# A change to a kernel

A Trainium2 kernel in raw Bass. Each change is traced through the code before it is run; then its result is given, and at the end why.

## The inputs

From the reference program:

~~~python
kernel_name = 'mk_seq_preln_d1_jaxref_r4_d5dede'
_drawn_inputs = setup_inputs
def setup_inputs(seed: int=0):
    np.random.seed(seed)
    _w = jnp.asarray
    def _L0_attn_setup():
        import math
        import jax, jax.numpy as jnp
        import numpy as np
        D_MODEL = 256
        N_HEADS = 16
        HEAD_DIM = D_MODEL // N_HEADS
        B, L = (1, 1024)
        def _slopes(n_heads):
            ratio = 2.0 ** (-8.0 / n_heads)
            return jnp.asarray([ratio ** (i + 1) for i in range(n_heads)], dtype=jnp.float32)
        key = jax.random.key(seed)
        ks = jax.random.split(key, 5)
        scale = 1.0 / math.sqrt(D_MODEL)
        return {'x': jax.random.normal(ks[0], (B, L, D_MODEL), dtype=jnp.float32), 'q_w': jax.random.normal(ks[1], (D_MODEL, D_MODEL), dtype=jnp.float32) * scale, 'k_w': jax.random.normal(ks[2], (D_MODEL, D_MODEL), dtype=jnp.float32) * scale, 'v_w': jax.random.normal(ks[3], (D_MODEL, D_MODEL), dtype=jnp.float32) * scale, 'o_w': jax.random.normal(ks[4], (D_MODEL, D_MODEL), dtype=jnp.float32) * scale}
    _L0_attn_in = _L0_attn_setup()
    def _L0_ffn_setup():
        import jax, jax.numpy as jnp
        import numpy as np
        B, S, D, F, E = (8, 256, 256, 1024, 8)
        EPS = 1e-05
        key = jax.random.key(seed)
        ks = jax.random.split(key, 4)
        s = 0.02
        return {'input_features': jax.random.normal(ks[0], (B, S, D), jnp.float32), 'centroids': jax.random.normal(ks[1], (E, D), jnp.float32) * 0.1, 'ln_g': jnp.ones((E, D), jnp.float32), 'ln_b': jnp.zeros((E, D), jnp.float32), 'w1': jax.random.normal(ks[2], (E, D, F), jnp.float32) * s, 'b1': jnp.zeros((E, F), jnp.float32), 'w2': jax.random.normal(ks[3], (E, F, D), jnp.float32) * s, 'b2': jnp.zeros((E, D), jnp.float32)}
    _L0_ffn_in = _L0_ffn_setup()
    _d = {'L0_attn_x': _L0_attn_in['x'], 'L0_attn_q_w': _L0_attn_in['q_w'], 'L0_attn_k_w': _L0_attn_in['k_w'], 'L0_attn_v_w': _L0_attn_in['v_w'], 'L0_attn_o_w': _L0_attn_in['o_w'], 'L0_ffn_centroids': _L0_ffn_in['centroids'], 'L0_ffn_ln_g': _L0_ffn_in['ln_g'], 'L0_ffn_ln_b': _L0_ffn_in['ln_b'], 'L0_ffn_w1': _L0_ffn_in['w1'], 'L0_ffn_b1': _L0_ffn_in['b1'], 'L0_ffn_w2': _L0_ffn_in['w2'], 'L0_ffn_b2': _L0_ffn_in['b2']}
    _x0 = _d['L0_attn_x']
    _d['L0_attn_x'] = jax.random.normal(jax.random.fold_in(jax.random.key(seed), 1), (4, 1024, 256), dtype=_x0.dtype)
    del _x0
    return _d
def setup_inputs(seed=0):
    import zlib
    import numpy as np
    out = dict(_drawn_inputs(seed))
    spreads = {'L0_ffn_ln_g': (1.0, 0.6),
     'L0_ffn_ln_b': (0.0, 0.8),
     'L0_ffn_b1': (0.0, 0.41),
     'L0_ffn_b2': (0.0, 0.1)}
    factors = {}
    for name, (base, spread) in spreads.items():
        noise = np.random.default_rng([zlib.crc32(name.encode()), seed]).standard_normal(out[name].shape)
        drawn = base * np.exp(spread * noise) if base else spread * noise
        out[name] = jnp.asarray(drawn.astype(out[name].dtype))
    for name, factor in factors.items():
        out[name] = (out[name] * factor).astype(out[name].dtype)
    return out
~~~

## The kernel

This version passes the check below. Parts that the changes do not touch are left out, as marked.

~~~python
from contextlib import ExitStack
import concourse.bass as bass
from concourse import mybir
P = 128
B, L, D = 4, 1024, 256
H, HD = 16, 16
G = 4
HG = H // G
NG = B * G
KT = L // P
HALF = L // 2
F, E = 1024, 8
DC, FC = D // P, F // P
TOK = B * L
T = TOK // P
CH = TOK // HALF
TC = HALF // P
# ... lines 18 to 21 left out
PK = 2 * D + 1
# ... lines 23 to 25 left out
UNROLL = 3
KS, KE = 99, 102
# ... lines 28 to 33 left out
STEPS = [(0, k) for k in range(4)] + [(1, k) for k in range(8)]
NS = len(STEPS)
CHUNKS = [(3, 0), (1, 0), (2, 0), (0, 0),
          (6, 1), (5, 1), (7, 0), (7, 1), (6, 0), (5, 0), (4, 0), (4, 1)]
def first_col(s):
    half, kt = STEPS[s]
    return max(kt * P - half * HALF, 0)
# ... lines 41 to 46 left out
def first_group(j):
    return G + 2 * j
def chunk_in(n, stage):
    j, odd = divmod(n - G - stage, 2)
    return j if not odd and 0 <= j < CH - 2 else None
def ring_jobs():
    yield "maxima", 0, 0
    for n in range(NG):
        one, two, three = (chunk_in(n, stage) for stage in range(3))
        is_last = n == NG - 1
        for s in range(NS):
            if not is_last:
                for h in range(HG):
# ... lines 60 to 62 left out
            if s == 1 and two is not None:
                yield "proj", two, 1
            if s == OUT_TURN[1] and n > 0:
                yield "out", n - 1, 1
            if s == 5 and three is not None:
                yield "rank", three, 0
            if s == 6 and not is_last:
                yield "maxima", n + 1, 0
            if s in (7, 9) and one is not None:
# ... lines 72 to 74 left out
            if s in (9, 10) and two is not None:
                yield "yt", two, s - 9
            if s == 10 and is_last:
                yield "at", CH - 2, 0
            if s == 11:
                if one is not None:
                    yield "proj", one, 0
                if two is not None:
                    yield "aff", two, 0
                if is_last:
# ... lines 85 to 101 left out
def ring_table():
    banks, before, had = {}, {}, {}
    tail = None
    for i, job in enumerate(ring_jobs()):
        if job == ("proj", CH - 2, 0):
            tail = i
        if tail is None:
            banks[job] = RING[i % 3]
        else:
            banks[job] = TAIL_RING[(i - tail + 3) % 7]
        before[job] = had.get(banks[job], ("exp", 0, 0))
        had[banks[job]] = job
    return banks, before
RING_BANK, RING_BEFORE = ring_table()
def score_bank(n, s, h):
    if n == 0:
        return h % 2 if s < 3 else h
    return RING_BANK["chunk", n, (s, h)]
# ... lines 120 to 125 stand in the diff
                 ident, identh, before, later, mask, alibi, ones, tokens, consts, out):
    ctx = ExitStack()
    def sb(name, shape, dt):
        return ctx.enter_context(nc.sbuf_tensor(name, shape, dt))
    def sem(name):
        return ctx.enter_context(nc.semaphore(name))
    with ctx:
        qk_dram = nc.dram_tensor("qk_parts", [2, 3, B * D, L], BF16).ap()
        pk_dram = nc.dram_tensor("packed_tokens", [TOK, PK], F32).ap()
        list_dram = nc.dram_tensor("expert_lists", [LISTS, 1], I32).ap()
        identF = sb("identF", [P, P], F32)
        identB = sb("identB", [P, P], BF16)
        beforeB = sb("beforeB", [P, P], BF16)
        laterB = sb("laterB", [P, P], BF16)
        onesB = sb("onesB", [P, P], BF16)
        maskF = sb("maskF", [P, HALF], F32)
        wqkv = sb("wqkv", [P, 3, DC, D], F32)
        wos = sb("wos", [P, DC, D], F32)
# ... lines 144 to 148 left out
        b2r = sb("b2r", [P, E * D], F32)
        neg_half = sb("neg_half", [P, TC], F32)
        rec = sb("rec", [P, TC, HG], F32)
        mx = sb("mx", [P, 4, HG, TC], F32)
        nm = sb("nm", [P, 2, HG * TC], F32)
        mparts = sb("mparts", [P, 3, HG * TC], BF16)
        mrows = sb("mrows", [3 * HG * TC, 2, P], BF16)
# ... lines 156 to 169 left out
        mv = sb("mv", [P, 2, TC, 2], F32)
        var = sb("var", [P, 2, TC], F32)
        rstd = sb("rstd", [P, 2, TC], F32)
        small = sb("small", [P, 2, 6, TC], F32)
        ids_g = [sb(f"ids_g{u}", [P, 1], I32) for u in range(UNROLL)]
        ids_s = [sb(f"ids_s{u}", [P, 1], I32) for u in range(UNROLL)]
        alph = sb("alph", [P, UNROLL, 3], F32)
# ... lines 177 to 193 left out
        q_aug, k_aug, v_grp, probs = [], [], [], []
        for u in range(UNROLL):
            v, p0 = carve(p0, [2, HG, HALF], BF16)
            q_aug.append(v)
            v, p0 = carve(p0, [HG, L], BF16)
            k_aug.append(v)
        x_in, a0 = carve(p0, [2, TC, D])
        xn, a0 = carve(a0, [2, TC, D])
        xnT, a0 = carve(a0, [2, DC, HALF])
        p1 = p0
        for u in range(UNROLL):
            v, p1 = carve(p1, [HG, HALF])
            probs.append(v)
        assert a0 <= p1
        for u in range(UNROLL):
            v, p1 = carve(p1, [KT, HG, 32])
            v_grp.append(v)
        o_sb, p1 = carve(p1, [2, HALF])
        ao, c0 = carve(p1, [2, KT, D])
        parts, a0 = carve(p1, [2, 4, 3 * HALF], BF16)
        resid, a0 = carve(a0, [2, HALF])
        xr, c0 = carve(c0, [2, TC, D])
        aoT, c0 = carve(c0, [DC, HALF])
        ys, c0 = carve(c0, [TC, D])
        yT, c0 = carve(c0, [DC, HALF])
        pks, c0 = carve(c0, [2, TC, PK])
        w1s, w2_at = carve(0, [E, DC * F])
        w2s, d0 = carve(w2_at, [E, FC * D])
        gat, d0 = carve(d0, [UNROLL, PK])
        eT, d0 = carve(d0, [UNROLL, DC, P])
        hs, d0 = carve(d0, [F])
        hT, d0 = carve(d0, [FC, P])
        yo, d0 = carve(d0, [UNROLL, 2 * D])
        ps = ctx.enter_context(nc.psum_tensor("ps", [P, 8, HALF], F32))
# ... lines 228 to 231 left out
        fill = sem("fill")
# ... lines 233 to 243 left out
        resid_s = sem("resid_s")
        part2_s = sem("part2_s")
        part3_s = sem("part3_s")
        parts_out = [sem(f"parts_out{f}") for f in range(2)]
        v_ready = sem("v_ready")
        v_sb = sem("v_sb")
        aug_in = [sem(f"aug_in{u}") for u in range(UNROLL)]
        vg_s = sem("vg_s")
        s_ready = sem("s_ready")
        max_s = sem("max_s")
        comb_s = sem("comb_s")
        mneg_s = sem("mneg_s")
        mparts_s = sem("mparts_s")
        mt_ready = sem("mt_ready")
        mt_sb = sem("mt_sb")
# ... lines 259 to 264 stand in the diff
        rec_s = sem("rec_s")
        ao_s = sem("ao_s")
        xr_in = [sem(f"xr_in{f}") for f in range(2)]
        w1_in, w2_in = sem("w1_in"), sem("w2_in")
        at_ready = sem("at_ready")
        at_sb = sem("at_sb")
        proj_ready = sem("proj_ready")
        x1_s = sem("x1_s")
        dve_chain, pool_chain = sem("dve_chain"), sem("pool_chain")
        stats_c, rstd_c, small_s = sem("stats_c"), sem("rstd_c"), sem("small_s")
        y_s = sem("y_s")
        pk_s = sem("pk_s")
        pick_chain, pick_s = sem("pick_chain"), sem("pick_s")
        yt_ready, yt_sb = sem("yt_ready"), sem("yt_sb")
        aff_ready, aff_sb = sem("aff_ready"), sem("aff_sb")
# ... lines 280 to 284 left out
        pk_out = [sem(f"pk_out{f}") for f in range(2)]
# ... lines 286 to 290 left out
        idg_in = [sem(f"idg_in{u}") for u in range(UNROLL)]
        ids_in = [sem(f"ids_in{u}") for u in range(UNROLL)]
        gat_in = [sem(f"gat_in{u}") for u in range(UNROLL)]
# ... lines 294 to 302 left out
        out_s = [sem(f"out_s{u}") for u in range(UNROLL)]
# ... lines 304 to 307 left out
        def after(eng, s, value):
            if not (isinstance(value, int) and value <= 0):
                eng.wait_ge(s, value)
        def wait_apart(eng, s, value):
            after(eng, s, value)
            if not isinstance(value, int):
                eng.sem_inc(apart, 1)
        def chunks_of(eng, body):
            body(0, 0, False)
            body(0, 1, False)
            with eng.Fori(1, B - 1) as b:
                body(b, 0, False)
                body(b, 1, False)
            body(B - 1, 0, False)
            body(B - 1, 1, True)
        def groups_of(body):
            for n in range(NG):
                body(n, n % UNROLL)
        def tiles_of(eng, body):
            for u in range(UNROLL):
                body(u, u, 0)
            with eng.Fori(1, TILES // UNROLL - 1) as it:
                for u in range(UNROLL):
# ... lines 331 to 356 stand in the diff
            def load_x(b, f):
                src = x_rows[bass.ds(b * L + f * HALF, HALF), :].rearrange("(t p) d -> p t d", p=P)
                sp.dma_start(x_in[:, f], src).then_inc(x_got[f], 16)
            load_x(0, 0)
            sp.dma_start(identF[:, :], ident).then_inc(weights_in, 16)
            for i, w in enumerate((wq, wk, wv)):
                sp.dma_start(wqkv[:, i], w.rearrange("(c p) n -> p c n", p=P)).then_inc(weights_in, 16)
            load_x(0, 1)
            for at, t in ((0, b1), (E * FC, ln_g), (E * (FC + DC), ln_b), (E * (FC + 2 * DC), cent)):
                rows = t.rearrange("e (c p) -> (e c) p", p=P)
                sp.dma_start(tabs[at:at + rows.shape[0], :], rows).then_inc(weights_in, 16)
            sp.dma_start(wos[:, :, :], wo.rearrange("(c p) n -> p c n", p=P)).then_inc(const_in, 16)
            sp.dma_start(identB[:, :], identh).then_inc(const_in, 16)
            sp.dma_start(beforeB[:, :], before).then_inc(const_in, 16)
            sp.dma_start(laterB[:, :], later).then_inc(const_in, 16)
# ... lines 372 to 375 left out
            sp.dma_start(b2r[:, :], b2row.broadcast_to([P, E * D])).then_inc(const_in, 16)
            for u in range(UNROLL):
                sp.dma_start(q_aug[u][96:KS], ones.rearrange("r (f h t) -> r f h t", f=2, h=HG)).then_inc(const_in, 16)
                sp.dma_start(k_aug[u][KS:KE], ones.rearrange("r (h t) -> r h t", h=HG)).then_inc(const_in, 16)
            sp.wait_ge(fill, 1)
            sp.dma_start(list_dram.rearrange("(p c) o -> p (c o)", p=P), no_tok[:, :]).then_inc(lists_clear, 16)
            def load_group(n, u):
                for r, (a, c) in enumerate(zip(QPART, KPART)):
                    rows = slice(16 * r, 16 * r + 16)
                    q_src = qk_dram[0, a, bass.ds(n * 64, 64), :]
                    sp.dma_start(q_aug[u][rows], q_src.rearrange("(h d) (f t) -> d f h t", h=HG, f=2)
                                 ).then_inc(aug_in[u], 16)
                    k_src = qk_dram[1, c, bass.ds(n * 64, 64), :]
                    sp.dma_start(k_aug[u][rows], k_src.rearrange("(h d) t -> d h t", h=HG)
                                 ).then_inc(aug_in[u], 16)
                sp.dma_start(k_aug[u][96:99], alibi[bass.ds(n * 3, 3)]).then_inc(aug_in[u], 16)
            def chunk(b, f, last):
# ... lines 393 to 395 left out
                for i in range(4):
                    sp.wait_ge(part3_s, 8 * b + 4 * f + i + 1)
                    dst = qk_dram[i // 2, :, bass.ds(b * D + (i % 2) * P, P), f * HALF:(f + 1) * HALF]
# ... lines 399 to 408 left out
            def put_maxima(n, u, half):
                sp.wait_ge(mt_sb, 2 * n + half + 1)
                for a in range(3):
                    dst = q_aug[u][KS + a:KS + a + 1, half].rearrange("o h (t q) -> o (h t) q", q=P)
                    sp.dma_start(dst, mrows[16 * a:16 * a + 16, half, :]).then_inc(m_in[half], 16)
            def load_rows(j):
                after(sp, pk_s, j - 1)
                sp.dma_start(xr[:, j % 2], x_rows[j * HALF:(j + 1) * HALF, :].rearrange("(t p) d -> p t d", p=P)
                             ).then_inc(xr_in[j % 2], 16)
            def store_packed(j):
                sp.wait_ge(pk_s, j + 1)
                sp.wait_ge(score_s, j + 1)
                sp.dma_start(pk_rows[j], pks[:, j % 2]).then_inc(pk_out[j % 2], 16)
# ... lines 422 to 424 left out
            def load_w2(e):
                sp.dma_start(w2s[:, e].rearrange("p (c d) -> p c d", d=D),
                             w2[e].rearrange("(c p) d -> p c d", p=P)).then_inc(w2_in, 16)
            def group(n, u):
                one, three = chunk_in(n, 0), chunk_in(n, 2)
                put_maxima(n, u, 1)
                if one is not None:
# ... lines 432 to 434 left out
                if n + 2 < NG:
                    after(sp, st_ready, n * 24)
                    load_group(n + 2, (u + 2) % UNROLL)
                if n + 1 < NG:
                    put_maxima(n + 1, (u + 1) % UNROLL, 0)
                if three is not None:
                    store_packed(three)
# ... lines 442 to 458 left out
            sp.wait_ge(pv_s, NS * NG)
# ... lines 460 to 465 left out
            for f in range(2):
                sp.wait_ge(pk_out[f], 16 * CH // 2)
# ... lines 468 to 473 left out
            for u in range(UNROLL):
                load_ids(u, ids_g[u], idg_in[u])
            def tile(k, u, it):
                after(sp, out_s[u], 16 * it)
                load_ids(k, ids_s[u], ids_in[u])
                if not (isinstance(k, int) and k + UNROLL >= TILES):
                    sp.wait_ge(gat_in[u], 16 * it + 16)
                    load_ids(k + UNROLL, ids_g[u], idg_in[u])
            tiles_of(sp, tile)
            for u in range(UNROLL):
                sp.wait_ge(out_s[u], 16 * (TILES // UNROLL))
        @block.gpsimd
        def _(pool):
            pool.memset(neg_half[:, :], -0.5)
            pool.memset(no_tok[:, :], NO_TOKEN).then_inc(fill, 1)
# ... lines 489 to 491 left out
            for u in range(UNROLL):
                last = pool.memset(v_grp[u], 1.0)
            last.then_inc(fill, 1)
            def inv_std(f, k, s_stats, s_var, s_rstd):
                wait_apart(pool, s_stats, 2 * k)
                pool.tensor_scalar(var[:, f], mv[:, f, :, 1], EPS, None, ALU.add).then_inc(s_var, 1)
                pool.wait_ge(s_var, k)
                pool.tensor_tensor(rstd[:, f], var[:, f], neg_half[:, :], ALU.pow).then_inc(s_rstd, 1)
            inv_std(0, 1, stats, var_s, rstd_s)
            def chunk(b, f, last):
                if not last:
                    inv_std(1 - f, 2 * b + f + 2, stats, var_s, rstd_s)
                for i in range(4):
                    k = 8 * b + 4 * f + i + 1
                    pool.wait_ge(part2_s, k)
                    pool.tensor_tensor(parts[:, f, i, 2 * HALF:], resid[:, i % 2], parts[:, f, i, HALF:2 * HALF],
                                       ALU.subtract).then_inc(part3_s, 1)
            chunks_of(pool, chunk)
            def maxima_parts(n, half):
                k = 2 * n + half
                src = mx[:, 3 * half].rearrange("p h t -> p (h t)")
                v = nm[:, 0]
                r = nm[:, 1]
                if half == 0:
                    pool.wait_ge(max_s, 48 * n + 16)
                else:
                    pool.wait_ge(comb_s, n + 1)
                after(pool, mt_ready, k)
                pool.tensor_scalar(v, src, -1.0, None, ALU.mult).then_inc(mneg_s, 1)
                after(pool, mneg_s, 4 * k + 1)
                pool.tensor_copy(mparts[:, 0], v).then_inc(mneg_s, 1)
                after(pool, mneg_s, 4 * k + 2)
                pool.tensor_tensor(r, v, mparts[:, 0], ALU.subtract).then_inc(mneg_s, 1)
                after(pool, mneg_s, 4 * k + 3)
                pool.tensor_copy(mparts[:, 1], r).then_inc(mneg_s, 1)
                after(pool, mneg_s, 4 * k + 4)
                pool.tensor_tensor(mparts[:, 2], r, mparts[:, 1], ALU.subtract).then_inc(mparts_s, 1)
            def group_values(n, u):
                src = va[:, bass.ds(n * KT * 64, KT * 64)].rearrange("p (k h d) -> p k h d", k=KT, h=HG)
                pool.tensor_copy(v_grp[u][:, :, :, 0:HD], src).then_inc(vg_s, 1)
            pool.wait_ge(v_sb, 2 * CH)
            group_values(0, 0)
            maxima_parts(0, 0)
            maxima_parts(0, 1)
            pool.wait_ge(lists_clear, 16)
            links = [0]
            def link(ins):
                links[0] += 1
                ins.then_inc(pool_chain, 1)
                pool.wait_ge(pool_chain, links[0])
            def deviations(j):
                f = j % 2
                pool.wait_ge(stats_c, 2 * j + 2)
                link(pool.tensor_scalar(small[:, f, 0], mv[:, f, :, 1], EPS, None, ALU.add))
                pool.tensor_tensor(rstd[:, f], small[:, f, 0], neg_half[:, :], ALU.pow).then_inc(rstd_c, 1)
            def second_norm(j):
                f = j % 2
                pool.wait_ge(rstd_c, j + 1)
                link(pool.tensor_tensor(small[:, f, 1], rstd[:, f], rstd[:, f], ALU.mult))
                link(pool.tensor_tensor(small[:, f, 2], small[:, f, 1], mv[:, f, :, 1], ALU.mult))
                link(pool.tensor_scalar(small[:, f, 2], small[:, f, 2], EPS, None, ALU.add))
                pool.tensor_tensor(small[:, f, 3], small[:, f, 2], neg_half[:, :], ALU.pow)
                pool.tensor_scalar(small[:, f, 4], rstd[:, f], 1.0, None, ALU.add)
                pool.tensor_tensor(small[:, f, 5], rstd[:, f], mv[:, f, :, 0], ALU.mult).then_inc(small_s, 1)
            def count_experts(j):
                f = j % 2
                pool.wait_ge(pick_s, j + 1)
                link(pool.tensor_tensor(halves[:, 0:2], ohB[:, f, 0:2], ohB[:, f, 2:4], ALU.add))
                link(pool.tensor_tensor(halves[:, 2], halves[:, 0], halves[:, 1], ALU.add))
                pool.tensor_tensor(cumB[:, 1 - f], cumB[:, f], halves[:, 2], ALU.add).then_inc(oh_s, 1)
            def put_slots(j):
                f = j % 2
                pool.wait_ge(rank_sb, j + 1)
                after(pool, ids_out[f], 16 * TC * (j // 2))
                link(pool.tensor_tensor(places[:, :, :], ranks[:, f], ohB[:, f], ALU.mult))
                link(pool.tensor_tensor(places[:, :, 0:4], places[:, :, 0:4], places[:, :, 4:8], ALU.add))
# ... lines 568 to 598 stand in the diff
            count_experts(CH - 3)
            deviations(CH - 2)
            second_norm(CH - 2)
            put_slots(CH - 3)
            deviations(CH - 1)
            second_norm(CH - 1)
            put_ids(CH - 3)
            for j in (CH - 2, CH - 1):
                count_experts(j)
                put_slots(j)
                put_ids(j)
            for f in range(2):
                pool.wait_ge(ids_out[f], 16 * TC * CH // 2)
            pool.sem_inc(lists_done, 1)
            def gather(u, rounds):
                wait_apart(pool, idg_in[u], 16 * rounds)
                pool.indirect_dma_start(
                    out=gat[:, u], out_offset=None, in_=pk_dram,
# ... lines 617 to 620 left out
            for u in range(UNROLL):
                gather(u, 1)
            def tile(k, u, it):
                wait_apart(pool, yo_s, k + 1)
                if not (isinstance(k, int) and k + UNROLL >= TILES):
                    gather(u, it + 2)
                wait_apart(pool, ids_in[u], 16 * it + 16)
                pool.indirect_dma_start(
                    out=out_rows, out_offset=bass.IndirectOffsetOnAxis(ap=ids_s[u][:, 0:1], axis=0),
                    in_=yo[:, u, D:2 * D], in_offset=None,
# ... lines 631 to 633 left out
        def _(act):
# ... lines 635 to 641 left out
            def chunk(b, f, last):
                for i in range(4):
                    act.wait_ge(qk_ready, 8 * b + 4 * f + i + 1)
                    after(act, parts_out[f], 64 * b)
                    act.activation(parts[:, f, i, 0:HALF], ps[:, 2 + i, :], ACT.Copy,
                                   scale=HD ** -0.5 if i < 2 else 1.0).then_inc(part1_s, 1)
                if not last:
                    copy_xt(2 * b + f + 2, 1 - f)
                for w in range(2):
                    act.wait_ge(v_ready, 4 * b + 2 * f + w + 1)
                    dst = va[:, bass.ds(b * G * KT * 64, G * KT * 64)].rearrange("p (g k c) -> p k g c", g=G, k=KT)
                    k0 = 4 * f + 2 * w
                    for k in range(2):
                        last_copy = act.copy(dst[:, k0 + k],
                                             ps[:, 6 + w, k * D:(k + 1) * D].rearrange("p (g c) -> p g c", g=G))
                    last_copy.then_inc(v_sb, 1)
            chunks_of(act, chunk)
            def copy_mt(n, half):
                act.wait_ge(mt_ready, 2 * n + half + 1)
                after(act, m_in[half], 48 * n)
                bank = RING_BANK["maxima", n, half]
                act.copy(mrows[:, half, :], ps[0:48, bank, 0:P // 2].bitcast(BF16)).then_inc(mt_sb, 1)
            def copy_o(n, half):
                act.wait_ge(pv_s, 12 * n + (12 if half else 4))
                after(act, ot_ready, 2 * n + half - 1)
# ... lines 667 to 670 left out
            def copy_yt(j, c):
                act.wait_ge(yt_ready, 2 * j + c + 1)
                act.copy(yT[:, c], ps[:, RING_BANK["yt", j, c], :]).then_inc(yt_sb, 1)
            def copy_aff(j):
                act.wait_ge(aff_ready, j + 1)
                after(act, pick_s, j - 1)
# ... lines 677 to 682 left out
            def group(n, u):
                one, two, three = (chunk_in(n, stage) for stage in range(3))
                for s in range(NS):
                    c = first_col(s)
                    if s == 0 and three is not None:
                        copy_aff(three)
                    if s == 1:
                        copy_mt(n, 1)
                    if s == 6 and three is not None:
                        copy_rank(three)
                    if s == 7 and n + 1 < NG:
                        copy_mt(n + 1, 0)
                    if s in (8, 10) and one is not None:
                        copy_at(one, s // 10)
                    if s in (10, 11) and two is not None:
                        copy_yt(two, s - 10)
                    if s == NS - 1 and n == NG - 1:
                        copy_at(CH - 2, 0)
                    for p in range(2):
                        act.wait_ge(st_ready, 24 * n + 2 * s + p + 1)
                        if p == 0:
                            after(act, pv_s, 12 * n + s - 2)
                        act.activation(probs[s % 3][:, 2 * p:2 * p + 2, c:], ps[:, 2 * p:2 * p + 2, c:],
                                       ACT.Exp).then_inc(exp_s, 1)
# ... lines 707 to 731 left out
            def tile(k, u, it):
                e = expert_of(k)
                act.wait_ge(gat_in[u], 16 * it + 16)
                act.activation(alph[:, u, 0:1], gat[:, u, 2 * D:2 * D + 1], ACT.Exp, scale=-1.0).then_inc(alph_s, 1)
                act.wait_ge(ht_ready, 2 * k + 1)
                for c in range(4):
                    last = act.activation(hT[:, c], ps[:, 3, c * P:(c + 1) * P], ACT.Relu,
                                          bias=tabT[:, bass.ds(e * FC + c, 1)])
                last.then_inc(ht_act, 1)
# ... lines 741 to 745 left out
        def _(dve):
            def norm_stats(src, f, k, s_stats):
                for t in range(TC):
                    last = dve.bn_stats(st6[:, f, t], src[:, f, t])
                last.then_inc(s_stats, 1)
                wait_apart(dve, s_stats, 2 * k - 1)
                for t in range(TC):
                    last = dve.bn_aggr(mv[:, f, t], st6[:, f, t])
                last.then_inc(s_stats, 1)
            def normalise(dst, src, f, k, s_rstd, s_out):
                dve.wait_ge(s_rstd, k)
                for t in range(TC):
                    last = dve.tensor_scalar(dst(t), src[:, f, t], mv[:, f, t, 0:1], rstd[:, f, t:t + 1],
                                             ALU.subtract, ALU.mult)
                last.then_inc(s_out, 1)
# ... lines 761 to 777 left out
            def out_view(n, half):
                return ps[:, RING_BANK["out", n, half], :].rearrange("p (t h c) -> p t h c", t=TC, h=HG)
            def sum_reciprocals(n, half):
                dve.wait_ge(ot_ready, 2 * n + half + 1)
                after(dve, ao_s, 2 * n + half)
                dve.reciprocal(rec[:, :, :], out_view(n, half)[:, :, :, HD]).then_inc(rec_s, 1)
            def attention_out(n, half):
                dve.wait_ge(rec_s, 2 * n + half + 1)
                b, g = divmod(n, G)
                dst = ao[:, b % 2, half * TC:(half + 1) * TC, g * HG * HD:(g + 1) * HG * HD].rearrange(
                    "p t (h c) -> p t h c", h=HG)
                dve.tensor_tensor(dst, out_view(n, half)[:, :, :, 0:HD], rec[:, :, :].unsqueeze(3).broadcast_to([P, TC, HG, HD]),
                                  ALU.mult).then_inc(ao_s, 1)
            def step_maxima(n, s, between=None):
                if s == 0:
                    after(dve, mparts_s, 2 * n - 1)
                if s == 4:
                    after(dve, mparts_s, 2 * n)
                for h in range(HG):
                    maximum(n, s, h)
                    if between is not None:
                        between(h)
                if s == NS - 1:
                    dve.wait_ge(max_s, 48 * n + 48)
                    dve.tensor_tensor(mx[:, 3], mx[:, 1], mx[:, 2], ALU.max).then_inc(comb_s, 1)
            def chunk(b, f, last):
                if not last:
                    layer_norm(b + f, 1 - f, 2 * b + f + 2)
                for i in range(4):
                    k = 8 * b + 4 * f + i + 1
                    p1 = parts[:, f, i, 0:HALF]
                    if last:
                        for c in range(DC):
                            maximum(0, i // 2, (2 * i + c) % HG)
                    dve.wait_ge(part1_s, k)
                    after(dve, part3_s, k - 2)
                    dve.scalar_tensor_tensor(out=resid[:, i % 2], in0=ps[:, 2 + i, :],
                                             scalar=HD ** -0.5 if i < 2 else 1.0, in1=p1,
                                             op0=ALU.mult, op1=ALU.subtract).then_inc(resid_s, 1)
# ... lines 817 to 819 left out
            for s in range(2, NS):
                step_maxima(0, s)
            dve.wait_ge(fill, 2)
            for f in range(2):
                dve.wait_ge(parts_out[f], 64 * B)
            def residual(j, w):
# ... lines 826 to 828 left out
                rows = xr[:, f, 2 * w:2 * w + 2].rearrange("p t d -> p (t d)")
                dve.tensor_tensor(rows, ps[:, RING_BANK["proj", j, w], :], rows, ALU.add).then_inc(x1_s, 1)
            def row_stats(j):
                f = j % 2
                dve.wait_ge(x1_s, 2 * j + 2)
                for t in range(TC):
                    last = dve.bn_stats(st6[:, f, t], xr[:, f, t])
                last.then_inc(stats_c, 1)
            def row_means(j):
                f = j % 2
                dve.wait_ge(stats_c, 2 * j + 1)
                for t in range(TC):
                    last = dve.bn_aggr(mv[:, f, t], st6[:, f, t])
                last.then_inc(stats_c, 1)
            def pick(j, i):
                f = j % 2
                top = pks[:, f, :, 2 * D]
                if i == 0:
                    dve.wait_ge(aff_sb, j + 1)
                    after(dve, pk_out[f], 16 * (j // 2))
                    dve.tensor_reduce(top, affs[:, f], AX, ALU.max).then_inc(score_s, 1)
                elif i == 1:
                    dve.wait_ge(score_s, j + 1)
                    dve.tensor_tensor(rt[:, 0], affs[:, f], top.unsqueeze(2).broadcast_to([P, TC, E]),
                                      ALU.is_ge).then_inc(pick_chain, 1)
                elif i == 2:
                    dve.wait_ge(pick_chain, 3 * j + 1)
                    prefer = cst[:, 0:E].unsqueeze(1).broadcast_to([P, TC, E])
                    dve.tensor_tensor(rt[:, 1], rt[:, 0], prefer, ALU.mult).then_inc(pick_chain, 1)
# ... lines 858 to 860 left out
                else:
                    dve.wait_ge(pick_chain, 3 * j + 3)
                    after(dve, slot_s, j - 1)
                    dve.tensor_tensor(ohB[:, f], rt[:, 1], rs[:, :].unsqueeze(2).broadcast_to([P, TC, E]),
                                      ALU.is_equal).then_inc(pick_s, 1)
            def group(n, u):
                two, three = chunk_in(n, 1), chunk_in(n, 2)
                for s in range(NS):
                    def between(h):
# ... lines 870 to 874 left out
                        if two is not None:
                            if s in (0, 2) and h == 0:
                                residual(two, s // 2)
                            if s == 3 and h == 0:
                                row_stats(two)
                            if s == 3 and h == 1:
                                row_means(two)
                        if three is not None:
                            if s == 1:
                                pick(three, h)
                            if s == 2 and h == 0:
                                pick(three, 4)
# ... lines 887 to 893 left out
            def link(ins):
                links[0] += 1
                ins.then_inc(dve_chain, 1)
# ... lines 897 to 906 left out
            make_y(dve, CH - 2)
# ... lines 908 to 910 left out
            pack(dve, CH - 2)
            for i in range(5):
                pick(CH - 2, i)
            make_y(dve, CH - 1)
            pack(dve, CH - 1)
# ... lines 916 to 918 left out
            link(dve.tensor_tensor(tt[:, 0, 0:E], ps[:, RING_BANK["count", CH, 0], 0:E], cst[:, E:2 * E], ALU.subtract))
# ... lines 920 to 929 left out
            link(dve.tensor_tensor(past, number, ends, ALU.is_ge))
            link(dve.tensor_reduce(tt[:, 3, 0:TILES], past, AX, ALU.add))
            link(dve.tensor_tensor(past, past, tt[:, 1, 0:E - 1].unsqueeze(1).broadcast_to([P, TILES, E - 1]),
                                   ALU.mult))
            link(dve.tensor_reduce(tt[:, 4, 0:TILES], past, AX, ALU.add))
            link(dve.tensor_tensor(tt[:, 5, 0:TILES], cst[:, 48:48 + TILES], tt[:, 4, 0:TILES], ALU.subtract))
            link(dve.tensor_scalar(tt[:, 6, 0:TILES], tt[:, 3, 0:TILES], float(LIST), None, ALU.mult))
            link(dve.scalar_tensor_tensor(out=tt[:, 7, 0:TILES], in0=tt[:, 5, 0:TILES], scalar=float(P),
                                          in1=tt[:, 6, 0:TILES], op0=ALU.mult, op1=ALU.add))
# ... lines 939 to 944 left out
            def scale_shift(k, u):
                e = expert_of(k)
                dve.wait_ge(et_ready, k + 1)
                for c in range(DC):
                    last = dve.tensor_scalar(eT[:, u, c], ps[:, 0, c * P:(c + 1) * P],
                                             tabT[:, bass.ds(e * DC + (E * FC + c), 1)],
                                             tabT[:, bass.ds(e * DC + (E * (FC + DC) + c), 1)], ALU.mult, ALU.add)
                last.then_inc(et_sb, 1)
# ... lines 953 to 955 left out
            def tile(k, u, it):
# ... lines 957 to 959 left out
                for c in range(4, FC):
                    last = dve.tensor_scalar(hT[:, c], ps[:, 4, (c - 4) * P:(c - 3) * P],
                                             tabT[:, bass.ds(e * FC + c, 1)], 0.0, ALU.add, ALU.max)
                last.then_inc(ht_dve, 1)
                if left >= 1:
                    hidden(k + 1)
                if left >= 2:
                    scale_shift(k + 2, (u + 2) % UNROLL)
# ... lines 968 to 972 left out
                after(dve, out_s[u], 16 * it)
                dve.tensor_tensor(yo[:, u, 0:D], ps[:, 5 + u, 0:D], b2r[:, bass.ds(e * D, D)],
                                  ALU.add).then_inc(y_chain, 1)
                dve.wait_ge(y_chain, 3 * k + 3)
                dve.scalar_tensor_tensor(out=yo[:, u, D:2 * D], in0=yo[:, u, 0:D], scalar=alph[:, u, 2:3],
                                         in1=gat[:, u, D:2 * D], op0=ALU.mult, op1=ALU.add).then_inc(yo_s, 1)
# ... lines 979 to 983 left out
        def _(pe):
            def transpose(dst, src, rows=P):
                return pe.transpose(dst, src, identF[0:rows, 0:rows])
            pe.wait_ge(weights_in, 16 * 8)
            def turn(k, f):
                pe.wait_ge(xn_s, k)
                for c in range(DC):
                    for t in range(TC):
                        last = transpose(ps[:, c, t * P:(t + 1) * P], xn[:, f, t, c * P:(c + 1) * P])
                    last.then_inc(xt_ready, 1)
# ... lines 994 to 997 left out
            def ring_free(*job):
                assert next(in_order) == job, job
                kind, n, at = RING_BEFORE[job]
                if kind == "exp":
                    if job[0] in ("chunk", "maxima"):
                        return
                    pe.wait_ge(exp_s, 24 * NG)
# ... lines 1005 to 1020 left out
            def score_chunk(n, u, s, h):
# ... lines 1022 to 1025 left out
                else:
                    after(pe, max_s, k - 3 if s > 3 else k - 1)
                pe.matmul(ps[:, score_bank(n, s, h), 0:chunk_cols(s)],
                          q_aug[u][0:KS, t // 4, h, (t % 4) * P:(t % 4 + 1) * P],
                          k_aug[u][0:KS, h, c * HALF:c * HALF + chunk_cols(s)],
                          start=True, stop=True).then_inc(s_ready, 1)
            def chunk(b, f, last):
                k = 2 * b + f + 1
                pe.wait_ge(xt_sb, 2 * k)
                for i in range(4):
                    m = (i % 2) * P
                    after(pe, resid_s, 8 * b + 4 * f + i - 3)
                    for c in range(DC):
# ... lines 1039 to 1042 left out
                        if last:
# ... lines 1044 to 1046 left out
                            score_chunk(0, 0, i // 2, (2 * i + c) % HG)
                if not last:
                    turn(k + 1, 1 - f)
                for w in range(2):
                    after(pe, v_sb, 4 * b + 2 * f + w - 1)
                    for t in range(2):
                        for c in range(DC):
                            at = (2 * w + t) * P
                            mm = pe.matmul(ps[:, 6 + w, t * D:(t + 1) * D], xnT[:, f, c, at:at + P],
                                           wqkv[:, 2, c, :], start=(c == 0), stop=(c == DC - 1))
                        if t == 1:
                            mm.then_inc(v_ready, 1)
                        if last:
                            score_chunk(0, 0, 2, 2 * w + t)
            chunks_of(pe, chunk)
            def turn_maxima(n, half):
                k = 2 * n + half
                pe.wait_ge(mparts_s, k + 1)
                ring_free("maxima", n, half)
                bank = RING_BANK["maxima", n, half]
                pe.transpose(ps[0:48, bank, 0:P // 2].bitcast(BF16), mparts.rearrange("p a c -> p (a c)"),
                             identB[:, :]).then_inc(mt_ready, 1)
            def exp_scores(n, u, s, p):
                half, kt = STEPS[s]
                c = first_col(s)
# ... lines 1072 to 1079 stand in the diff
                half, kt = STEPS[s]
                c = first_col(s)
                if s == 0:
# ... lines 1083 to 1089 stand in the diff
                mm.then_inc(pv_s, 1)
            def turn_output(n, half):
                pe.wait_ge(o_sb_s, 2 * n + half + 1)
                ring_free("out", n, half)
                bank = RING_BANK["out", n, half]
                for t in range(TC):
                    mm = transpose(ps[:, bank, t * P:(t + 1) * P], o_sb[:, half, t * P:(t + 1) * P])
                mm.then_inc(ot_ready, 1)
            pe.wait_ge(resid_s, 4 * CH)
            pe.wait_ge(v_sb, 2 * CH)
            for s in range(3, NS):
                for h in range(HG):
                    score_chunk(0, 0, s, h)
                if s == 6:
                    turn_maxima(0, 0)
            def turn_attention(j, c):
                b, half = j // 2, j % 2
                pe.wait_ge(ao_s, 2 * (G * b + G - 1) + half + 1)
# ... lines 1108 to 1112 left out
            def project(j, w):
# ... lines 1114 to 1116 left out
                for t in range(2):
                    at = (2 * w + t) * P
                    for c in range(DC):
                        mm = pe.matmul(ps[:, bank, t * D:(t + 1) * D], aoT[:, c, at:at + P], wos[:, c, :],
                                       start=(c == 0), stop=(c == DC - 1))
                mm.then_inc(proj_ready, 1)
            def turn_y(j, c):
                pe.wait_ge(y_s, j + 1)
                ring_free("yt", j, c)
                bank = RING_BANK["yt", j, c]
                for t in range(TC):
                    mm = transpose(ps[:, bank, t * P:(t + 1) * P], ys[:, t, c * P:(c + 1) * P])
                mm.then_inc(yt_ready, 1)
# ... lines 1130 to 1156 left out
            def group(n, u):
                nxt = (u + 1) % UNROLL
                is_last = n == NG - 1
                one, two, three = (chunk_in(n, stage) for stage in range(3))
                for s in range(NS):
                    if s == 0:
                        pe.wait_ge(m_in[0], 48 * n + 48)
                        if not is_last:
                            pe.wait_ge(aug_in[nxt], 16 * AUG_DMAS * ((n + 1) // UNROLL + 1))
                    if s == 4:
                        pe.wait_ge(m_in[1], 48 * n + 48)
                    behind = (n, u, s - 2) if s >= 2 else (n - 1, (u + 2) % UNROLL, NS - 2 + s)
                    exp_scores(n, u, s, 0)
                    if not is_last:
# ... lines 1171 to 1173 left out
                    if not is_last:
# ... lines 1175 to 1177 left out
                    if not is_last:
# ... lines 1179 to 1181 left out
                    if s == 1 and two is not None:
                        project(two, 1)
                    if s == OUT_TURN[1] and n > 0:
                        turn_output(n - 1, 1)
                    if s == 5 and three is not None:
                        rank(three)
                    if s == 6 and not is_last:
                        turn_maxima(n + 1, 0)
                    if s in (7, 9) and one is not None:
# ... lines 1191 to 1193 left out
                    if s in (9, 10) and two is not None:
                        turn_y(two, s - 9)
                    if s == 10 and is_last:
                        turn_attention(CH - 2, 0)
                    if s == 11:
                        if one is not None:
                            project(one, 0)
                        if two is not None:
                            affinity(two)
                        if is_last:
                            turn_attention(CH - 2, 1)
            pe.wait_ge(max_s, 4 * NS)
            groups_of(group)
            values(NG - 1, 0, NS - 2)
            project(CH - 2, 0)
            values(NG - 1, 0, NS - 1)
# ... lines 1210 to 1227 left out
            def turn_tokens(k, u, rounds):
                pe.wait_ge(gat_in[u], 16 * rounds)
                after(pe, et_sb, k)
# ... lines 1231 to 1251 left out
            def down(k, u, left, it):
                e = expert_of(k)
                for half, s in ((0, ht_act), (1, ht_dve)):
                    pe.wait_ge(s, k + 1)
                    for c in range(4 * half, 4 * half + 4):
                        mm = pe.matmul(ps[:, 5 + u, 0:D], hT[:, c], w2_cols[:, bass.ds(e * (FC * D) + c * D, D)],
                                       start=(c == 0), stop=(c == FC - 1))
                    if half == 0 and left >= 2:
                        turn_tokens(k + 2, (u + 2) % UNROLL, it + 1 if u == 0 else it + 2)
                mm.then_inc(ye_ready, 1)
            def tile(k, u, it):
                left = TILES - 1 - k if isinstance(k, int) else TILES
                turn_hidden(k)
                if left >= 1:
                    up(k + 1, (u + 1) % UNROLL)
# ... lines 1267 to 1273 left out
def shape_constants():
# ... lines 1275 to 1277 left out
    before = np.triu(np.ones((P, P), np.float32), 1).astype(bf16)
# ... lines 1279 to 1281 left out
    slope = np.array([2.0 ** (-8.0 / H * (i + 1)) for i in range(H)], np.float32)
# ... lines 1283 to 1288 left out
    alibi = np.stack(parts).reshape(3, G, HG, L).transpose(1, 0, 2, 3).reshape(G * 3, HG, L)
# ... lines 1290 to 1297 left out
    return {"ident": eye, "identh": eye.astype(bf16), "before": before, "later": later, "mask": mask,
            "alibi": alibi, "ones": np.ones((3, HG * L), bf16), "tokens": tokens, "consts": consts}
_INS = ["L0_attn_x", "L0_attn_q_w", "L0_attn_k_w", "L0_attn_v_w", "L0_attn_o_w", "L0_ffn_centroids",
        "L0_ffn_ln_g", "L0_ffn_ln_b", "L0_ffn_w1", "L0_ffn_b1", "L0_ffn_w2", "L0_ffn_b2"]
def kernel(**inputs):
# ... lines 1303 to 1313 left out
    args.append(nc.dram_tensor("out_0_dram", (B, L, D), _mybir.dt.float32, kind="ExternalOutput").ap())
# ... lines 1315 to 1317 left out
~~~

## The check

Each version is built for the chip and then run in the instruction-level simulator with its race detector on. The run must end, and the outputs must be finite and agree with the reference within bounds. A version can fail by a data race, a semaphore race, a deadlock, NaN or inf, wrong values, a read of memory that it has not written, or a refusal by the build. The simulator fills memory that was never written with NaN and refuses most reads of bytes that still belong to an earlier tile.

## Change 1, to the kernel above

~~~diff
--- before.py
+++ after.py
@@ -120,6 +120,8 @@
 def on_diagonal(s):
     half, kt = STEPS[s]
     return kt // 4 == half
+def steep(n, h):
+    return 2.0 ** (-8.0 / H * (n % G * HG + h + 1)) * (P - 1) > 80.0
 OUT_AT = (OUT_TURN[0] + 1, OUT_TURN[1] + 1)
 DIAG = [s for s in range(NS) if on_diagonal(s)]
 def layer_kernel(nc, x, wq, wk, wv, wo, cent, ln_g, ln_b, w1, b1, w2, b2,
@@ -259,6 +261,7 @@
         m_in = [sem(f"m_in{h}") for h in range(2)]
         st_ready = sem("st_ready")
         exp_s = sem("exp_s")
+        causal_s = sem("causal_s")
         pv_s = sem("pv_s")
         o_sb_s = sem("o_sb_s")
         ot_ready = sem("ot_ready")
@@ -331,26 +334,32 @@
                     body(it * UNROLL + u, u, it)
             for u in range(UNROLL):
                 body(TILES - UNROLL + u, u, TILES // UNROLL - 1)
-        def make_y(eng, j):
+        def make_y(eng, j, rows=range(TC)):
             f = j % 2
-            eng.wait_ge(rstd_c, j + 1)
-            after(eng, yt_ready, 2 * j)
-            after(eng, pk_s, j)
-            for t in range(TC):
-                last = eng.tensor_scalar(ys[:, t], xr[:, f, t], mv[:, f, t, 0:1], rstd[:, f, t:t + 1],
-                                         ALU.subtract, ALU.mult)
-            last.then_inc(y_s, 1)
-        def pack(eng, j):
+            if 0 in rows:
+                eng.wait_ge(rstd_c, j + 1)
+                after(eng, yt_ready, 2 * j)
+                after(eng, pk_s, j)
+            for t in rows:
+                ins = eng.tensor_scalar(ys[:, t], xr[:, f, t], mv[:, f, t, 0:1], rstd[:, f, t:t + 1],
+                                        ALU.subtract, ALU.mult)
+                if t == TC - 1:
+                    ins.then_inc(y_s, 1)
+        def pack(eng, j, pieces=range(2 * TC)):
             f = j % 2
-            eng.wait_ge(y_s, j + 1)
-            eng.wait_ge(small_s, j + 1)
-            after(eng, pk_out[f], 16 * (j // 2))
-            for t in range(TC):
-                eng.tensor_scalar(pks[:, f, t, 0:D], ys[:, t], small[:, f, 3, t:t + 1], None, ALU.mult)
-            for t in range(TC):
-                last = eng.tensor_scalar(pks[:, f, t, D:2 * D], xr[:, f, t], small[:, f, 4, t:t + 1],
-                                         small[:, f, 5, t:t + 1], ALU.mult, ALU.subtract)
-            last.then_inc(pk_s, 1)
+            if 0 in pieces:
+                eng.wait_ge(y_s, j + 1)
+                eng.wait_ge(small_s, j + 1)
+                after(eng, pk_out[f], 16 * (j // 2))
+            for piece in pieces:
+                t = piece % TC
+                if piece < TC:
+                    eng.tensor_scalar(pks[:, f, t, 0:D], ys[:, t], small[:, f, 3, t:t + 1], None, ALU.mult)
+                else:
+                    ins = eng.tensor_scalar(pks[:, f, t, D:2 * D], xr[:, f, t], small[:, f, 4, t:t + 1],
+                                            small[:, f, 5, t:t + 1], ALU.mult, ALU.subtract)
+                    if t == TC - 1:
+                        ins.then_inc(pk_s, 1)
         block = ctx.enter_context(nc.Block())
         @block.sync
         def _(sp):
@@ -568,31 +577,57 @@
                 link(pool.tensor_tensor(places[:, :, 0:2], places[:, :, 0:2], places[:, :, 2:4], ALU.add))
                 link(pool.tensor_tensor(places[:, :, 0], places[:, :, 0], places[:, :, 1], ALU.add))
                 pool.tensor_copy(slot[:, f], places[:, :, 0]).then_inc(slot_s, 1)
-            def put_ids(j):
+            def put_ids(j, rows=range(TC)):
                 pool.wait_ge(slot_s, j + 1)
-                for t in range(TC):
+                for t in rows:
                     pool.indirect_dma_start(
                         out=list_dram, out_offset=bass.IndirectOffsetOnAxis(ap=slot[:, j % 2, t:t + 1], axis=0),
                         in_=tok_id[:, j * TC + t:j * TC + t + 1], in_offset=None,
                         bounds_check=LISTS - 1, oob_is_err=False).then_inc(ids_out[j % 2], 16)
+            def select_causal(n, s):
+                c = first_col(s)
+                block_cols = probs[s % 3][:, :, c:c + P]
+                pool.wait_ge(exp_s, 24 * n + 2 * s + 2)
+                pool.affine_select(out=block_cols, in_=block_cols, pattern=[[0, HG], [1, P]], compare_op=ALU.is_ge,
+                                   fill=0.0, base=0, channel_multiplier=-1).then_inc(causal_s, 1)
             def group(n, u):
                 is_last = n == NG - 1
                 two, three = chunk_in(n, 1), chunk_in(n, 2)
-                if not is_last:
-                    after(pool, pv_s, 12 * n)
-                    group_values(n + 1, (u + 1) % UNROLL)
-                if three is not None:
-                    count_experts(three)
-                if not is_last:
-                    maxima_parts(n + 1, 0)
-                if two is not None:
-                    deviations(two)
-                    make_y(pool, two)
-                    second_norm(two)
-                    pack(pool, two)
-                if three is not None:
-                    put_slots(three)
-                    put_ids(three)
+                packing = three
+                for s in range(NS):
+                    if s in DIAG:
+                        select_causal(n, s)
+                    if s in (0, 1) and packing is not None:
+                        pack(pool, packing, (6 + s,))
+                    if s == 2 and not is_last:
+                        after(pool, pv_s, 12 * n)
+                        group_values(n + 1, (u + 1) % UNROLL)
+                    if s == 3 and three is not None:
+                        count_experts(three)
+                    if s == 4 and not is_last:
+                        maxima_parts(n + 1, 0)
+                    if two is not None:
+                        if s == 4:
+                            deviations(two)
+                            make_y(pool, two, (0,))
+                        if s == 5:
+                            make_y(pool, two, (1, 2))
+                        if s == 6:
+                            make_y(pool, two, (3,))
+                            second_norm(two)
+                        if s == 7:
+                            pack(pool, two, (0, 1))
+                        if s in (8, 9):
+                            pack(pool, two, (s - 6,))
+                        if s in (10, 11):
+                            pack(pool, two, (s - 6,))
+                    if three is not None:
+                        if s == 6:
+                            put_slots(three)
+                        if s == 7:
+                            put_ids(three, (0, 1))
+                        if s in (8, 9):
+                            put_ids(three, (s - 6,))
                 if not is_last:
                     maxima_parts(n + 1, 1)
             groups_of(group)
@@ -1072,8 +1107,8 @@
                 after(pe, exp_s, 24 * n + 2 * s + p - 1)
                 for h in (2 * p, 2 * p + 1):
                     mm = pe.matmul(ps[:, h, c:], k_aug[u][0:KE, h, kt * P:(kt + 1) * P],
-                                   q_aug[u][0:KE, half, h, c:], start=True, stop=s not in DIAG)
-                    if s in DIAG:
+                                   q_aug[u][0:KE, half, h, c:], start=True, stop=not (s in DIAG and steep(n, h)))
+                    if s in DIAG and steep(n, h):
                         mm = pe.matmul(ps[:, h, c:c + P], identB[:, :], laterB[:, :], start=False, stop=True)
                 mm.then_inc(st_ready, 1)
             def values(n, u, s):
@@ -1083,7 +1118,10 @@
                     pe.wait_ge(vg_s, n + 1)
                 if s in (0, 4):
                     after(pe, o_sb_s, 2 * n + half)
-                pe.wait_ge(exp_s, 24 * n + 2 * s + 2)
+                if s in DIAG:
+                    pe.wait_ge(causal_s, len(DIAG) * n + DIAG.index(s) + 1)
+                else:
+                    pe.wait_ge(exp_s, 24 * n + 2 * s + 2)
                 for h in range(HG):
                     mm = pe.matmul(ps[32 * h:32 * h + 32, 6, c:], v_grp[u][:, kt, h, :], probs[s % 3][:, h, c:],
                                    start=(kt == 0), stop=(s in (3, NS - 1)))
~~~

### Trace

**1. The diff, hunk by hunk.**
- `steep(n, h)` is a new build-time test on slope.
- `causal_s` is a new semaphore.
- `make_y` and `pack` take row or piece subsets. They touch `ys`, `pks`, `xr`, `mv`, `rstd`, `small` and the semaphores `y_s`, `pk_s`, `rstd_c`, `small_s`, `pk_out`, `yt_ready`.
- Pool gets `put_ids` by rows, a `select_causal` over `probs[s % 3]`, and a `group` spread over twelve steps.
- `exp_scores` adds the `laterB` matmul only when steep (PSUM banks 0 to 3).
- `values` waits on `causal_s` for diagonal steps.

**2. Which heads are steep, and do the others overflow?** With H = 16, the first slope is 2^-0.5 = 0.707, and 0.707·127 = 89.8 > 80, so it is steep. The second is 0.5·127 = 63.5, so it is not. A masked key in the diagonal block exceeds the row's own diagonal term by at most 63.5 plus a difference of q·k scores. Those scores have spread near 1 after normalisation and the 0.25 scale, so the exponent stays well under about 88. `exp` stays finite, and the select then overwrites those elements.

**3. Is the select's triangle right?** The value is `base + p*(-1) + j` = j − p, kept where >= 0. Partitions of `probs` are keys (stationary `k_aug`), and columns are queries from `c`. Key p is kept for query j >= p, which is causal. `DIAG` is s = 0..3 and 8..11, where `c` is 0, 128, 256, 384 each time, so `c:c + P` fits in 512. The operand is SBUF only, which GpSimd may reach.

**4. Accumulation flags.** For non-steep heads the single matmul has `start=True` and `stop=True`. For steep heads the second has `start=False` into columns that the first wrote in the same bank. Both forms are closed groups.

**5. Ordering on `probs`.** The ACT write increments `exp_s`. Pool waits for 24n+2s+2, which covers both halves, and increments `causal_s`. PE waits for 8n+index+1: n = 0, s = 0 gives 1; n = 0, s = 8 gives 5; n = 15, s = 11 gives 128. Pool issues the selects in the same order. Reuse by exp s+3 waits `pv_s` 12n+s+1, which is values(s) finished and so the select finished. The write-after-read is covered by `after(act, pv_s, 12 * n + s - 2)`.

**6. Can the new Pool waits close a cycle inside a middle group, say n = 6 (three = 0) or n = 5 (two = 0)?**
- `count_experts` at s = 3 needs pick(three, 4), done by DVE at its step 2.
- `maxima_parts(n+1, 0)` at s = 4 needs DVE step 3, fed by PE step 3. PE at that point needs only values(1) and so causal index 1, already issued.
- `deviations` at s = 4 needs DVE's `row_means` at step 3.
- `put_slots` at s = 6 needs the rank from PE step 5 and ACT's copy before its exp 6. PE step 5 needs values(3), whose select Pool has passed.
- PE's `turn_y` at s = 9 needs `y_s` from Pool s = 6, and the values before it reach only step 7, not diagonal.

The middle groups run.

**7. Do the split pieces add up?** `make_y` runs rows 0, then 1 and 2, then 3, with `y_s` at row 3. `pack` for `two` runs pieces 0,1 at s = 7, then 2, 3 (s = 8, 9), then 4, 5 (s = 10, 11). Pieces 6 and 7 come from `if s in (0, 1) and packing is not None: pack(pool, packing, (6 + s,))` with `packing = three`, so they belong to the next group. Only piece 7 has t = TC − 1 = 3 and reaches `ins.then_inc(pk_s, 1)`.

**8. Trips for that carry-over.** `chunk_in(n, stage)` solves n − 4 − stage = 2j with 0 <= j < CH − 2, where CH = 4096/512 = 8, so j < 6.
- j = 0: two at n = 5, three at n = 6. Piece 7 runs in group 6, step 1; `pk_s` becomes 1.
- j = 2: two at n = 9, three at n = 10; `pk_s` becomes 3.
- j = 4: two at n = 13, three at n = 14; `pk_s` becomes 5.
- j = 5: two at n = 15, three at n = 16.

`groups_of` runs `range(NG)`, NG = 16, so n stops at 15. At n = 15, chunk_in(15, 2) has 9 = 2·4+1, odd, so `three` is None and pieces 6 and 7 do not run there.

**9. Does something after the loop finish chunk 5?** The Pool code after `groups_of(group)` begins directly with `count_experts(CH - 3)`, then `deviations(CH - 2)`, `second_norm(CH - 2)`, `put_slots(CH - 3)` and so on. None of these calls `pack`. The hunk ends at `groups_of(group)` and the next printed line follows it, so no unseen line lies between. Some DVE lines before `make_y(dve, CH - 2)` are left out, but they are unchanged, and the `pieces` argument is new, so they cannot ask for pieces 6 and 7. The old code packed chunk 5 whole in group 15 on Pool, so they had no need to pack it.

**10. Who waits for the sixth increment?** `make_y(dve, CH - 2)` has j = 6 and executes `after(eng, pk_s, j)`, a wait for `pk_s` >= 6. Pool has supplied 5. The later increments come from `pack(dve, CH - 2)` and `pack(dve, CH - 1)`, both behind that same wait on DVE's in-order queue. DVE therefore never passes. `store_packed(5)` on SP would need the same value by `sp.wait_ge(pk_s, j + 1)`. The final waits, `sp.wait_ge(pk_out[f], 16 * CH // 2)` = 64, cannot be met for f = 1 either.

**11. Could a race be seen earlier?** Deferred pieces 6 and 7 of chunk j read `xr[:, f]` and `small[:, f]`. The refill of that `xr` half for j + 2 waits `after(sp, pk_s, j - 1)`, which for chunk j + 2 is `pk_s` >= j + 1, set by piece 7 of j. `small` of that parity is rewritten by Pool at group n + 4, behind Pool's own wait on `pk_s` in `make_y` of the next chunk. Pool's `make_y` of the next chunk starts two groups later, after `yt_ready` and `pk_s`. The `pks` half is stored only after `pk_s`. `put_ids` pieces are still issued (0,1), 2, 3 by s = 9, and the `slot` reuse waits for `ids_out` in `put_slots`. No unordered pair appears in the printed lines.

**12. Weighing.** The causal select and its semaphore hold up. The lost pieces 6 and 7 of chunk CH − 3 leave `pk_s` at 5 against a wait for 6 on every schedule. The forecast is a hang at the tail of the attention phase, with DVE stopped in `make_y(dve, CH - 2)` and the other engines behind it.

Verdict before the run: it deadlocks (chance of passing: 2 in 100).

### Result

The version deadlocked.

~~~text
DeadlockException: Deadlock detected!
simulate(): machine quiescent with 15 timeline(s) still parked — deadlock:
  Core 0: DVE waits for SP, SP waits for DVE.
  The program has branches, so an instruction said to be still to come may never run.
  Core 0: DVE is stuck at I-6363 (EventSemaphore, just before kernel.py:865): xr_in1 (Sem146) is 48 and must be >= 64. SP I-611 (DMACopy, kernel.py:425) would add 16, bu
~~~

## Trying a fix

Steps 8 to 10 found the fault. The message stops DVE earlier: `xr_in1` is 48 because the fourth load of that half, `load_rows(7)`, waits for `pk_s` >= 6, and Pool supplied 5. Its text is cut. Pool must run chunk 5's pieces 6 and 7 after the loop.

~~~diff
--- before.py
+++ after.py
@@ -632,4 +632,5 @@
                     maxima_parts(n + 1, 1)
             groups_of(group)
+            pack(pool, CH - 3, (6, 7))
             count_experts(CH - 3)
             deviations(CH - 2)
~~~

Pieces 6 and 7 need no new wait: piece 0 in group 15 already took them. Piece 7 raises `pk_s` to 6, which frees the load of chunk 7 and `make_y(dve, CH - 2)`. Both pieces come before Pool rewrites `small[:, 1]`, and before the refill of `xr[:, 1]`, which waits for them. The counts then match the original. The remaining risk is a value or race fault in the tail that the deadlock hid. Chance of passing: 90 in 100.

The patched version passed the check.

The pass, in the simulator and not on a chip, confirms that the missing pieces held the tail back, and the check finds no second fault behind them. The patch cures the fault: it runs omitted work and keeps the select, `steep` and the split. Chunk 5's last two pieces now follow group 15's steps instead of running among them. Issuing them at s = 11 of that group is another place to mend. No margin of `steep` beyond these inputs is proven.

## Why change 1 failed

The deciding rule is in the code: a wait passes only when the increments add up to its value, and a stage deferred by one trip needs a further trip or an epilogue for its last item, unless the last trip runs that item's part itself. Before the change, `pack(pool, two)` ran whole in one group, so no piece was carried past `range(NG)`. A chip would hang as well (not run); the debugging page of the Trainium skill lists unsatisfiable semaphore waits as a cause of hangs.

The trace in hindsight. The verdict was right, and steps 8 and 9 decided it, with step 10's count of five increments against a wait for six.

Step 12 misplaces the stop: "with DVE stopped in `make_y(dve, CH - 2)`". DVE stops earlier, waiting for the last load into `xr[:, 1]`. Step 10 rightly finds that DVE cannot pass `make_y(dve, CH - 2)`, but it does not look for an earlier wait. The call of `load_rows(7)` and DVE's lines just before that `make_y` are left out, so the place of the stop comes from the message. Step 11 wrote that load's condition, `pk_s` >= j + 1, but did not apply it to j = 5.

Step 2 rests on an estimate of the score spread, and step 6 partly on left-out waits. The patched version keeps the select and the `steep` test, and its pass supports both in the simulator, for these inputs.

To carry over. When a pipelined loop defers part of a stage to the next trip, list the last item's trips and check that a trip or an epilogue runs the deferred part, especially the piece carrying the increment. Then find every wait on that count, buffer reloads on the DMA queue included.
